# A change to a kernel

A Trainium2 kernel in raw Bass. Each change is traced through the code before it is run; then its result is given, and at the end why.

## The inputs

From the reference program:

~~~python
kernel_name = 'mk_xattn_seq_d1_seqx_r4_a8b0ba'
_drawn_inputs = setup_inputs
def setup_inputs(seed: int=0):
    np.random.seed(seed)
    _w = jnp.asarray
    def _rec_inputs():
        import jax
        import jax.numpy as jnp
        _rk = jax.random.key(seed)
        x = -0.0003929 + 0.9999 * jax.random.normal(jax.random.fold_in(_rk, 1), (1, 2048, 256), jnp.float32)
        _lenS = 2048 - jax.random.randint(jax.random.fold_in(_rk, 7), (1,), 0, max(1, 2048 // 4) + 1, jnp.int32)
        _lenS2 = 1601 - jax.random.randint(jax.random.fold_in(_rk, 8), (1,), 0, max(1, 1601 // 4) + 1, jnp.int32)
        _ctx_1024P = jax.random.normal(jax.random.fold_in(_rk, 11), (1, 16, 256), jnp.float32)
        _ctx_1024c = jax.random.dirichlet(jax.random.fold_in(_rk, 511), 0.3 * jnp.ones((16,), jnp.float32), (1, 1601))
        _ctx_1024t = jnp.einsum('bsk,bkd->bsd', _ctx_1024c, _ctx_1024P)
        _ctx_1024t = _ctx_1024t * jax.lax.rsqrt(jnp.mean(jnp.square(_ctx_1024t)) + 1e-12) * 0.953939
        ctx_1024 = 0.000227908 + 0.99994 * (_ctx_1024t + 0.3 * jax.random.normal(jax.random.fold_in(_rk, 611), (1, 1601, 256), jnp.float32))
        itok_BxS_0_255 = jax.random.randint(jax.random.fold_in(_rk, 12), (1, 2048), 0, 64, jnp.int32)
        return (x, ctx_1024, itok_BxS_0_255)
    x, ctx_1024, itok_BxS_0_255 = _rec_inputs()
    def _L0_xattn_setup():
        import jax, jax.numpy as jnp
        import numpy as np
        import math
        EPS_RMS = 1.1920929e-07
        EPS_DEN = 1e-06
        def rmsnorm(x, gamma):
            ms = jnp.mean(x * x, axis=-1, keepdims=True)
            return x * jax.lax.rsqrt(ms + EPS_RMS) * gamma
        key = jax.random.key(seed)
        ks = jax.random.split(key, 8)
        B, T, K, D = (4, 1024, 64, 256)
        x_tokens = jax.random.normal(ks[0], (B, T, D), dtype=jnp.float32)
        ctx = jax.random.normal(ks[1], (B, K, D), dtype=jnp.float32)
        idx = jnp.sort(jax.random.randint(ks[2], (B, T), 0, K), axis=-1)
        s = 1.0 / math.sqrt(D)
        Wq = jax.random.normal(ks[3], (D, D), dtype=jnp.float32) * s
        Wk = jax.random.normal(ks[4], (D, D), dtype=jnp.float32) * s
        Wv = jax.random.normal(ks[5], (D, D), dtype=jnp.float32) * s
        Wo = jax.random.normal(ks[6], (D, D), dtype=jnp.float32) * s
        return {'x_tokens': x_tokens, 'ctx': ctx, 'ctx_index_per_token': idx, 'gamma_q': jnp.ones((D,), jnp.float32), 'gamma_kv': jnp.ones((D,), jnp.float32), 'Wq': Wq, 'Wk': Wk, 'Wv': Wv, 'Wo': Wo}
    _L0_xattn_all = _L0_xattn_setup()
    _L0_xattn_in = {k: v for k, v in _L0_xattn_all.items() if k in ('gamma_q', 'gamma_kv', 'Wq', 'Wk', 'Wv', 'Wo')}
    del _L0_xattn_all
    return {'x': x, 'ctx_1024': ctx_1024, 'itok_BxS_0_255': itok_BxS_0_255, 'L0_xattn_gamma_q': _L0_xattn_in['gamma_q'], 'L0_xattn_gamma_kv': _L0_xattn_in['gamma_kv'], 'L0_xattn_Wq': _L0_xattn_in['Wq'], 'L0_xattn_Wk': _L0_xattn_in['Wk'], 'L0_xattn_Wv': _L0_xattn_in['Wv'], 'L0_xattn_Wo': _L0_xattn_in['Wo']}
def setup_inputs(seed=0):
    import zlib
    import numpy as np
    out = dict(_drawn_inputs(seed))
    spreads = {'L0_xattn_gamma_q': (1.0, 0.2), 'L0_xattn_gamma_kv': (1.0, 0.2)}
    factors = {}
    for name, (base, spread) in spreads.items():
        noise = np.random.default_rng([zlib.crc32(name.encode()), seed]).standard_normal(out[name].shape)
        drawn = base * np.exp(spread * noise) if base else spread * noise
        out[name] = jnp.asarray(drawn.astype(out[name].dtype))
    for name, factor in factors.items():
        out[name] = (out[name] * factor).astype(out[name].dtype)
    return out
~~~

## The kernel

This version passes the check below. Lines that stand in the diff are not repeated here, as marked.

~~~python
from contextlib import ExitStack
import numpy as np
import concourse.bass as bass
from concourse import mybir
F32 = mybir.dt.float32
F32R = mybir.dt.float32r
I32 = mybir.dt.int32
ALU = mybir.AluOpType
ACT = mybir.ActivationFunctionType
AX_X = mybir.AxisListType.X
P = 128
EPS_RMS = 1.1920929e-07
# ... lines 13 to 27 stand in the diff
    with ExitStack() as stack:
        def sb(name, shape, dt=F32):
            return stack.enter_context(nc.sbuf_tensor(name, shape, dt))
        def sem(name):
            return stack.enter_context(nc.semaphore(name))
        wq = sb("wq", [P, C, D])
        wkv = sb("wkv", [P, C, 2 * D])
        wo = sb("wo", [P, C, D])
        gq = sb("gq", [P, C])
        gkv = sb("gkv", [P, C])
        ident = sb("ident", [P, P])
# ... lines 39 to 61 stand in the diff
        weight = sb("weight", [P, NH])
        total = sb("total", [P, 2 * HEADS])
        total_b = sb("total_b", [P, 2 * HEADS])
        inverse = sb("inverse", [P, 2 * HEADS])
        weight_n = sb("weight_n", [P, NH])
        wv = sb("wv", [P, 2, G])
        part = sb("part", [P, 2, D])
        o = sb("o", [P, 2, 2, D])
# ... lines 70 to 78 stand in the diff
        ps_k = stack.enter_context(nc.psum_tensor("ps_k", [P, G], F32))
# ... lines 80 to 89 stand in the diff
        stored = sem("stored")
# ... lines 91 to 109 stand in the diff
        q_copied = sem("q_copied")
        bound_ready = sem("bound_ready")
        k_picked = sem("k_picked")
        v_picked = sem("v_picked")
        multiplied = sem("multiplied")
        scored = sem("scored")
        weighed = sem("weighed")
        totalled = sem("totalled")
        bounded = sem("bounded")
        inverted = sem("inverted")
        normalised = sem("normalised")
        v_weighed = sem("v_weighed")
        half_summed = sem("half_summed")
        summed = sem("summed")
        turned = sem("turned")
        turned_copied = sem("turned_copied")
# ... lines 126 to 161 stand in the diff
                    sp.wait_ge(q_ready, p - 1)
                sp.dma_start(xt[:, p % 2], x_t_tiles[:, :, p * PAIR:(p + 1) * PAIR]).then_inc(in_x[p % 2], 16)
                sp.dma_start(xs[:, 2 * p:2 * p + 2], x_tiles[:, 2 * p:2 * p + 2]).then_inc(in_x[p % 2], 16)
            def store(p):
# ... lines 166 to 206 stand in the diff
                    reach(act, bound_ready, n)
                    nc.scalar.activation(x_sq[:], xs[:, n], ACT.Square, scale=SQUARE_SCALE,
                                         accum_out=bound[:, n:n + 1]).then_inc(bound_ready, 1)
            def copy_q(p):
                act.wait_ge(q_ready, p + 1)
                reach(act, multiplied, p - 1)
                nc.scalar.activation(q[:, p % 2], ps_qy[:], ACT.Copy).then_inc(q_copied, 1)
            def copy_turned(p):
                act.wait_ge(turned, p + 1)
                reach(act, y_ready, p - 1)
                nc.scalar.activation(o_t[:, p % 2], ps_t[:], ACT.Copy).then_inc(turned_copied, 1)
            def copy_y(p):
# ... lines 219 to 275 stand in the diff
                dve.wait_ge(in_index_rest, 16)
                dve.wait_ge(in_index, 16)
                nc.vector.memset(far_k[:], 0.0).then_inc(far_cleared, 1)
                nc.vector.memset(far_v[:], 0.0).then_inc(far_cleared, 1)
# ... lines 280 to 313 stand in the diff
                add_far(ps_k, far_k, p, k_picked, p + 1, far_k_joined)
                nc.vector.tensor_tensor(prod[:].rearrange(by_pair, a=2, j=NEIGHBOURS),
                                        ps_k[:].rearrange(by_pair, a=2, j=NEIGHBOURS),
                                        q[:, p % 2].unsqueeze(2).to_broadcast([P, 2, NEIGHBOURS, D]),
                                        ALU.mult).then_inc(multiplied, 1)
                dve.wait_ge(multiplied, p + 1)
                reach(dve, weighed, p)
                nc.vector.tensor_reduce(score[:], prod[:].rearrange("p (n d) -> p n d", d=HD), AX_X,
                                        ALU.add).then_inc(scored, 1)
                dve.wait_ge(scored, p + 1)
                nc.vector.scalar_tensor_tensor(out=weight[:], in0=score[:], scalar=0.0, in1=score[:], op0=ALU.max,
                                               op1=ALU.mult).then_inc(weighed, 1)
                dve.wait_ge(weighed, p + 1)
                nc.vector.tensor_reduce(total[:].rearrange("p (a h) -> p a h", a=2),
                                        weight[:].rearrange("p (a j h) -> p a h j", a=2, j=NEIGHBOURS), AX_X,
                                        ALU.add).then_inc(totalled, 1)
                dve.wait_ge(totalled, p + 1)
                dve.wait_ge(bound_ready, 2 * p + 2)
                nc.vector.scalar_tensor_tensor(out=total_b[:].rearrange("p (a h) -> p a h", a=2),
                                               in0=bound[:, 2 * p:2 * p + 2].unsqueeze(2).to_broadcast([P, 2, HEADS]),
                                               scalar=BOUND * EPS_RMS,
                                               in1=total[:].rearrange("p (a h) -> p a h", a=2), op0=ALU.add,
                                               op1=ALU.max).then_inc(bounded, 1)
                dve.wait_ge(bounded, p + 1)
                nc.vector.reciprocal(inverse[:], total_b[:]).then_inc(inverted, 1)
                dve.wait_ge(inverted, p + 1)
                nc.vector.tensor_tensor(weight_n[:].rearrange("p (a j h) -> p a j h", a=2, j=NEIGHBOURS),
# ... lines 341 to 346 stand in the diff
                add_far(ps_v, far_v, p, v_picked, p + 1, far_v_joined)
                nc.vector.tensor_tensor(wv[:, p % 2].rearrange("p (n d) -> p n d", d=HD),
# ... lines 349 to 370 stand in the diff
                w = wv[:, p % 2].rearrange(by_pair_pool, a=2, j=NEIGHBOURS)
                nc.gpsimd.tensor_tensor(part[:], w[:, :, 0], w[:, :, 1], ALU.add).then_inc(half_summed, 1)
                pool.wait_ge(half_summed, p + 1)
                reach(pool, turned, p - 1)
                nc.gpsimd.tensor_tensor(o[:, p % 2], part[:], w[:, :, 2], ALU.add).then_inc(summed, 1)
            def add_x(p):
                pool.wait_ge(y_copied, p + 1)
# ... lines 378 to 406 stand in the diff
                if p == 0:
                    pe.wait_ge(wq_ready, C)
                reach(pe, q_copied, p)
                reach(pe, y_copied, p - 3)
                for a in range(2):
                    for c in range(C):
                        last = nc.tensor.matmul(ps_qy[:, a], xt[:, p % 2, c, a * P:(a + 1) * P], wq[:, c],
# ... lines 414 to 425 stand in the diff
                for a in range(2):
                    for c in range(C):
                        last = nc.tensor.transpose(ps_t[:, c, a * P:(a + 1) * P], o[:, p % 2, a, c * P:(c + 1) * P], ident[:])
                last.then_inc(turned, 1)
            def project_out(p):
                pe.wait_ge(turned_copied, p + 1)
                pe.wait_ge(q_copied, min(p + 4, PAIRS))
                reach(pe, y_copied, p)
                if p == 0:
                    pe.wait_ge(in_o, 16)
                for a in range(2):
                    for c in range(C):
                        last = nc.tensor.matmul(ps_qy[:, a], o_t[:, p % 2, c, a * P:(a + 1) * P], wo[:, c],
                                                start=c == 0, stop=c == C - 1)
                last.then_inc(y_ready, 1)
# ... lines 441 to 484 stand in the diff
        "x_t": x[0].T,
        "ctx": ctx,
        "ctx_t": ctx.T,
        "index_row": index,
        "index_cols": index.reshape(P, -1),
        "gamma_q": np.asarray(L0_xattn_gamma_q).reshape(-1, P).T,
        "gamma_kv": np.asarray(L0_xattn_gamma_kv).reshape(-1, P).T,
        "wq_t": np.asarray(L0_xattn_Wq).T,
        "wkv_t": np.concatenate([np.asarray(L0_xattn_Wk).T, np.asarray(L0_xattn_Wv).T], axis=1),
        "wo_t": np.asarray(L0_xattn_Wo).T,
    }
    arrays = {name: np.ascontiguousarray(a) for name, a in arrays.items()}
    nc = bacc.Bacc("TRN2", target_bir_lowering=False, num_devices=1)
    args = {n: nc.dram_tensor(n, a.shape, mybir.dt.from_np(a.dtype), kind="ExternalInput").ap()
            for n, a in arrays.items()}
    y = nc.dram_tensor("y", x[0].shape, F32, kind="ExternalOutput").ap()
    local_attention(nc, y=y, **args)
    r = run_bass_kernel_spmd(nc, [arrays], core_ids=[0])
    return r.results[0]["y"].reshape(x.shape)
~~~

## The check

Each version is built for the chip and then run in the instruction-level simulator with its race detector on. The run must end, and the outputs must be finite and agree with the reference within bounds. A version can fail by a data race, a semaphore race, a deadlock, NaN or inf, wrong values, a read of memory that it has not written, or a refusal by the build. The simulator fills memory that was never written with NaN and refuses most reads of bytes that still belong to an earlier tile.

## Change 1, to the kernel above

~~~diff
--- before.py
+++ after.py
@@ -13,15 +13,20 @@
 EPS_DEN = 1e-06
 HEADS = 16
 NEIGHBOURS = 3
+KEYS = 1601
+HALF = P // 2
+BLOCKS = -(-(KEYS + 1) // HALF)
+ALIAS = BLOCKS * HALF - 1
+ROWS = BLOCKS * HALF + 2
 def local_attention(nc, x, x_t, ctx, ctx_t, index_row, index_cols, gamma_q, gamma_kv, wq_t, wkv_t, wo_t, y):
     T, D = x.shape
     HD = D // HEADS
     C = D // P
-    BLOCKS = ctx.shape[0] // P
     PAIR = 2 * P
     PAIRS = T // PAIR
     LAST = PAIRS - 1
-    G = 2 * NEIGHBOURS * D
+    ND = NEIGHBOURS * D
+    G = 2 * ND
     NH = 2 * NEIGHBOURS * HEADS
     BOUND = EPS_DEN * HD
     SQUARE_SCALE = (BOUND / D) ** 0.5
@@ -39,23 +44,30 @@
         index_all = sb("index_all", [P, T], I32)
         index_part = sb("index_part", [P, T // P], I32)
         key_int = sb("key_int", [P, 1], I32)
+        key_half = sb("key_half", [P, 1])
         key = sb("key", [P, 1])
+        off_centre = sb("off_centre", [P, T // P])
         reach_part = sb("reach_part", [P, 1])
         reach_max = sb("reach_max", [1, 1])
         beyond = sb("beyond", [1, 1], I32)
-        cx = sb("cx", [P, D])
+        cx = sb("cx", [P, NEIGHBOURS, D])
         cx_sq = sb("cx_sq", [P, D])
-        cx_t = sb("cx_t", [P, C, P])
-        cx_tg = sb("cx_tg", [P, C, P])
-        norm = sb("norm", [P, 8])
-        scaled = sb("scaled", [P, 2 * D])
-        table_hi = sb("table_hi", [P, 2, D], F32R)
-        table_lo = sb("table_lo", [P, 2, D], F32R)
+        cx_t = sb("cx_t", [P, C, HALF + 2])
+        cx_tg = sb("cx_tg", [P, C, NEIGHBOURS, 2, HALF])
+        sums = sb("sums", [P, NEIGHBOURS])
+        mean = sb("mean", [P, NEIGHBOURS])
+        root = sb("root", [P, NEIGHBOURS])
+        root_inv = sb("root_inv", [P, NEIGHBOURS])
+        ratio = sb("ratio", [P, NEIGHBOURS])
+        root_2 = sb("root_2", [P, NEIGHBOURS])
+        rescale = sb("rescale", [P, NEIGHBOURS])
+        scaled = sb("scaled", [P, 2, ND])
+        table = sb("table", [P, 2, ND], F32R)
         xs = sb("xs", [P, T // P, D])
         xt = sb("xt", [P, 2, C, PAIR])
         x_sq = sb("x_sq", [P, D])
         bound = sb("bound", [P, T // P])
-        onehot = sb("onehot", [P, 2, NEIGHBOURS, PAIR], F32R)
+        onehot = sb("onehot", [P, T], F32R)
         q = sb("q", [P, 2, 2, D])
         prod = sb("prod", [P, G])
         score = sb("score", [P, NH])
@@ -70,9 +82,9 @@
         o_t = sb("o_t", [P, 2, C, PAIR])
         y_sb = sb("y_sb", [P, 2, 2, D])
         far_key = sb("far_key", [P, 1])
-        far_hi = sb("far_hi", [P, 2, D], F32R)
-        far_lo = sb("far_lo", [P, 2, D], F32R)
-        far_onehot = sb("far_onehot", [P, NEIGHBOURS, PAIR], F32R)
+        far_onehot = sb("far_onehot", [P, PAIR], F32R)
+        far_alias = sb("far_alias", [P, PAIR])
+        far_index = sb("far_index", [P, PAIR])
         far_start = sb("far_start", [P, 2])
         far_k = sb("far_k", [P, PAIRS, G])
         far_v = sb("far_v", [P, PAIRS, G])
@@ -80,10 +92,13 @@
         ps_v = stack.enter_context(nc.psum_tensor("ps_v", [P, G], F32))
         ps_qy = stack.enter_context(nc.psum_tensor("ps_qy", [P, 2, D], F32))
         ps_t = stack.enter_context(nc.psum_tensor("ps_t", [P, C, PAIR], F32))
-        in_table = sem("in_table")
+        in_index_part = sem("in_index_part")
+        in_cx = sem("in_cx")
+        in_cx_t = sem("in_cx_t")
         in_index = sem("in_index")
         in_index_rest = sem("in_index_rest")
-        in_index_part = sem("in_index_part")
+        in_k = sem("in_k")
+        in_v = sem("in_v")
         in_q = sem("in_q")
         in_o = sem("in_o")
         in_x = [sem("in_x_even"), sem("in_x_odd")]
@@ -91,19 +106,25 @@
         ident_zero = sem("ident_zero")
         ident_ready = sem("ident_ready")
         key_int_ready = sem("key_int_ready")
+        key_half_ready = sem("key_half_ready")
         key_ready = sem("key_ready")
+        off_centre_ready = sem("off_centre_ready")
         part_max_ready = sem("part_max_ready")
         part_max_turned = sem("part_max_turned")
         max_ready = sem("max_ready")
         beyond_ready = sem("beyond_ready")
         wq_ready = sem("wq_ready")
         cx_tg_ready = sem("cx_tg_ready")
-        cx_summed = sem("cx_summed")
-        norm_step = sem("norm_step")
+        rows_squared = sem("rows_squared")
+        mean_ready = sem("mean_ready")
         root_ready = sem("root_ready")
-        kv_ready = sem("kv_ready")
+        root_inv_ready = sem("root_inv_ready")
+        ratio_ready = sem("ratio_ready")
+        root_2_ready = sem("root_2_ready")
+        rescale_ready = sem("rescale_ready")
+        projected = sem("projected")
         scaled_ready = sem("scaled_ready")
-        hi_ready = sem("hi_ready")
+        rounded = sem("rounded")
         table_ready = sem("table_ready")
         onehot_ready = sem("onehot_ready")
         q_ready = sem("q_ready")
@@ -126,36 +147,64 @@
         y_ready = sem("y_ready")
         y_copied = sem("y_copied")
         finished = sem("finished")
+        last_half_summed = sem("last_half_summed")
+        last_summed = sem("last_summed")
+        last_turned = sem("last_turned")
+        last_turned_copied = [sem("last_turned_copied_0"), sem("last_turned_copied_1")]
+        last_y_ready = sem("last_y_ready")
+        last_finished = sem("last_finished")
         far_in = sem("far_in")
         far_cleared = sem("far_cleared")
         far_key_ready = sem("far_key_ready")
-        far_cx_tg = sem("far_cx_tg")
-        far_cx_summed = sem("far_cx_summed")
-        far_norm_step = sem("far_norm_step")
-        far_root = sem("far_root")
-        far_kv = sem("far_kv")
+        far_alias_ready = sem("far_alias_ready")
+        far_clamped = sem("far_clamped")
+        far_index_ready = sem("far_index_ready")
+        far_cx_tg_ready = sem("far_cx_tg_ready")
+        far_rows_squared = sem("far_rows_squared")
+        far_mean_ready = sem("far_mean_ready")
+        far_root_ready = sem("far_root_ready")
+        far_root_inv_ready = sem("far_root_inv_ready")
+        far_ratio_ready = sem("far_ratio_ready")
+        far_root_2_ready = sem("far_root_2_ready")
+        far_rescale_ready = sem("far_rescale_ready")
+        far_projected = sem("far_projected")
         far_scaled = sem("far_scaled")
-        far_hi_ready = sem("far_hi_ready")
+        far_rounded = sem("far_rounded")
         far_table_ready = sem("far_table_ready")
         far_onehot_ready = sem("far_onehot_ready")
         far_picked = sem("far_picked")
         far_added = sem("far_added")
         far_k_joined = sem("far_k_joined")
         far_v_joined = sem("far_v_joined")
+        near_steps = dict(tg=cx_tg_ready, squared=rows_squared, mean=mean_ready, root=root_ready,
+                          root_inv=root_inv_ready, ratio=ratio_ready, root_2=root_2_ready, rescale=rescale_ready,
+                          projected=projected, scaled=scaled_ready, rounded=rounded, table=table_ready)
+        far_steps = dict(tg=far_cx_tg_ready, squared=far_rows_squared, mean=far_mean_ready, root=far_root_ready,
+                         root_inv=far_root_inv_ready, ratio=far_ratio_ready, root_2=far_root_2_ready,
+                         rescale=far_rescale_ready, projected=far_projected, scaled=far_scaled, rounded=far_rounded,
+                         table=far_table_ready)
         block = stack.enter_context(nc.Block())
         x_tiles = x.rearrange("(n p) d -> p n d", p=P)
         y_tiles = y.rearrange("(n p) d -> p n d", p=P)
         x_t_tiles = x_t.rearrange("(c p) t -> p c t", p=P)
         ctx_t_tiles = ctx_t.rearrange("(c p) k -> p c k", p=P)
+        wkv_t_tiles = wkv_t.rearrange("(c p) n -> p c n", p=P)
+        ctx3 = bass.AP(tensor=ctx.tensor, offset=ctx.offset, ap=[[D, BLOCKS * HALF], [D, NEIGHBOURS], [1, D]])
+        TABLE_STEPS = 2 * NEIGHBOURS
+        FAR_LOADS = 3 * 16
         def reach(eng, semaphore, value):
             if not isinstance(value, int) or value > 0:
                 eng.wait_ge(semaphore, value)
+        BANK = 512
+        last_t = ps_k[:, 0:D].rearrange("p (c t) -> p c t", c=C)
+        last_y = [ps_k[:, BANK:BANK + D], ps_k[:, 2 * BANK:2 * BANK + D]]
         @block.sync
         def _(sp):
-            sp.dma_start(cx_t[:], ctx_t_tiles[:, :, 0:P]).then_inc(in_table, 16)
-            sp.dma_start(gkv[:], gamma_kv).then_inc(in_table, 16)
             sp.dma_start(index_part[:], index_cols).then_inc(in_index_part, 16)
-            sp.dma_start(wkv[:], wkv_t.rearrange("(c p) n -> p c n", p=P)).then_inc(in_table, 16)
+            sp.dma_start(cx[0:HALF], ctx3[0:HALF]).then_inc(in_cx, 16)
+            sp.dma_start(cx[HALF:P], ctx3[0:HALF]).then_inc(in_cx, 16)
+            sp.dma_start(wkv[:, :, 0:D], wkv_t_tiles[:, :, 0:D]).then_inc(in_k, 16)
+            sp.dma_start(wq[:], wq_t.rearrange("(c p) n -> p c n", p=P)).then_inc(in_q, 16)
             def load(p):
                 if p >= 2:
                     sp.wait_ge(in_x[p % 2], 32 * (p // 2))
@@ -166,41 +215,65 @@
                 sp.wait_ge(finished, p + 1)
                 sp.dma_start(y_tiles[:, 2 * p:2 * p + 2], xs[:, 2 * p:2 * p + 2]).then_inc(stored, 16)
             load(0)
+            sp.dma_start(wkv[:, :, D:2 * D], wkv_t_tiles[:, :, D:2 * D]).then_inc(in_v, 16)
             load(1)
+            sp.dma_start(index_all[:, PAIR:T], index_row[:, PAIR:T].broadcast_to([P, T - PAIR])).then_inc(in_index_rest, 16)
+            sp.dma_start(wo[:], wo_t.rearrange("(c p) n -> p c n", p=P)).then_inc(in_o, 16)
             sp.wait_ge(beyond_ready, 1)
             is_beyond = sp.value_load(beyond[0:1, 0:1], min_val=0, max_val=1)
             with sp.If(is_beyond > 0):
+                sp.wait_ge(in_cx, 32)
+                sp.wait_ge(in_cx_t, 32)
                 with sp.Fori(1, BLOCKS) as b:
-                    sp.wait_ge(table_ready, 1)
-                    sp.wait_ge(far_table_ready, b)
-                    sp.dma_start(cx_t[:], ctx_t_tiles[:, :, bass.ds(b * P, P)]).then_inc(far_in, 16)
-                    sp.dma_start(cx[:], ctx[bass.ds(b * P, P), :]).then_inc(far_in, 16)
-            for p in range(PAIRS + 2):
+                    sp.wait_ge(far_table_ready, (b - 1) * TABLE_STEPS + 1)
+                    sp.dma_start(cx_t[:], ctx_t_tiles[:, :, bass.ds(b * HALF, HALF + 2)]).then_inc(far_in, 16)
+                    sp.dma_start(cx[0:HALF], ctx3[bass.ds(b * HALF, HALF)]).then_inc(far_in, 16)
+                    sp.dma_start(cx[HALF:P], ctx3[bass.ds(b * HALF, HALF)]).then_inc(far_in, 16)
+                sp.wait_ge(far_table_ready, (BLOCKS - 1) * TABLE_STEPS + 1)
+                sp.dma_start(cx_t[:], ctx_t_tiles[:, :, 0:HALF + 2]).then_inc(far_in, 16)
+                sp.dma_start(cx[0:HALF], ctx3[0:HALF]).then_inc(far_in, 16)
+                sp.dma_start(cx[HALF:P], ctx3[0:HALF]).then_inc(far_in, 16)
+            for p in range(PAIRS):
                 if p + 2 <= LAST:
                     load(p + 2)
-                if p >= 2:
-                    store(p - 2)
-            sp.wait_ge(stored, 16 * PAIRS)
+                if p >= 1:
+                    store(p - 1)
+            for a in range(2):
+                sp.wait_ge(last_finished, a + 1)
+                n = 2 * LAST + a
+                sp.dma_start(y_tiles[:, n], xs[:, n]).then_inc(stored, 16)
+            sp.wait_ge(stored, 16 * (PAIRS + 1))
         @block.scalar
         def _(act):
+            act.dma_start(cx_t[:], ctx_t_tiles[:, :, 0:HALF + 2]).then_inc(in_cx_t, 16)
+            act.dma_start(gkv[:], gamma_kv).then_inc(in_cx_t, 16)
+            act.dma_start(gq[:], gamma_q).then_inc(in_q, 16)
             act.dma_start(index_all[:, 0:PAIR], index_row[:, 0:PAIR].broadcast_to([P, PAIR])).then_inc(in_index, 16)
-            act.dma_start(cx[:], ctx[0:P, :]).then_inc(in_table, 16)
-            act.dma_start(wq[:], wq_t.rearrange("(c p) n -> p c n", p=P)).then_inc(in_q, 16)
-            act.dma_start(gq[:], gamma_q).then_inc(in_q, 16)
-            act.dma_start(wo[:], wo_t.rearrange("(c p) n -> p c n", p=P)).then_inc(in_o, 16)
-            act.dma_start(index_all[:, PAIR:T], index_row[:, PAIR:T].broadcast_to([P, T - PAIR])).then_inc(in_index_rest, 16)
-            act.wait_ge(in_table, 64)
-            nc.scalar.activation(cx_sq[:], cx[:], ACT.Square, accum_out=norm[:, 0:1]).then_inc(cx_summed, 1)
-            act.wait_ge(norm_step, 1)
-            nc.scalar.activation(norm[:, 2:3], norm[:, 1:2], ACT.Sqrt).then_inc(root_ready, 1)
+            def row_roots(arrived, count, steps, n):
+                act.wait_ge(arrived, count)
+                for j in range(NEIGHBOURS):
+                    reach(act, steps["squared"], n * NEIGHBOURS + j)
+                    nc.scalar.activation(cx_sq[:], cx[:, j], ACT.Square,
+                                         accum_out=sums[:, j:j + 1]).then_inc(steps["squared"], 1)
+                act.wait_ge(steps["mean"], n + 1)
+                nc.scalar.activation(root[:], mean[:], ACT.Sqrt).then_inc(steps["root"], 1)
+            def round_table(kv, steps, n):
+                for j in range(NEIGHBOURS):
+                    act.wait_ge(steps["scaled"], n * TABLE_STEPS + kv * NEIGHBOURS + j + 1)
+                    nc.scalar.activation(table[:, kv, j * D:(j + 1) * D], scaled[:, kv, j * D:(j + 1) * D],
+                                         ACT.Copy).then_inc(steps["rounded"], 1)
             act.wait_ge(beyond_ready, 1)
             is_beyond = act.value_load(beyond[0:1, 0:1], min_val=0, max_val=1)
             with act.If(is_beyond > 0):
+                act.wait_ge(in_cx, 32)
+                nc.scalar.activation(cx_sq[:, 0:1], cx[:, 0, 0:1], ACT.Square).then_inc(far_rows_squared, 1)
                 with act.Fori(1, BLOCKS) as b:
-                    act.wait_ge(far_in, b * 32)
-                    nc.scalar.activation(cx_sq[:], cx[:], ACT.Square, accum_out=norm[:, 0:1]).then_inc(far_cx_summed, 1)
-                    act.wait_ge(far_norm_step, b * 4 - 3)
-                    nc.scalar.activation(norm[:, 2:3], norm[:, 1:2], ACT.Sqrt).then_inc(far_root, 1)
+                    row_roots(far_in, b * FAR_LOADS, far_steps, b - 1)
+                    round_table(0, far_steps, b - 1)
+                    round_table(1, far_steps, b - 1)
+                act.wait_ge(far_in, BLOCKS * FAR_LOADS)
+                act.wait_ge(far_rows_squared, 1 + (BLOCKS - 1) * NEIGHBOURS)
+            row_roots(in_cx, 32, near_steps, 0)
             def squares(p):
                 act.wait_ge(in_x[p % 2], 32 * (p // 2 + 1))
                 for n in (2 * p, 2 * p + 1):
@@ -219,57 +292,74 @@
                 act.wait_ge(y_ready, p + 1)
                 reach(act, finished, p - 1)
                 nc.scalar.activation(y_sb[:, p % 2], ps_qy[:], ACT.Copy).then_inc(y_copied, 1)
+            round_table(0, near_steps, 0)
             copy_q(0)
             squares(0)
+            round_table(1, near_steps, 0)
             copy_q(1)
             squares(1)
-            for p in range(PAIRS + 2):
+            for p in range(PAIRS + 1):
                 if p >= 2:
                     copy_y(p - 2)
-                if 1 <= p <= PAIRS:
+                if 1 <= p <= LAST:
                     copy_turned(p - 1)
                 if p + 2 <= LAST:
                     copy_q(p + 2)
                     squares(p + 2)
+            act.wait_ge(last_turned, 1)
+            nc.scalar.activation(o_t[:, LAST % 2, :, 0:P], ps_t[:, :, 0:P], ACT.Copy).then_inc(last_turned_copied[0], 1)
         @block.vector
         def _(dve):
-            def scale_context(arrived, count, done):
+            def scale_context(arrived, count, steps):
                 dve.wait_ge(arrived, count)
                 for c in range(C):
-                    nc.vector.tensor_scalar(cx_tg[:, c], cx_t[:, c], gkv[:, c:c + 1], None, ALU.mult).then_inc(done, 1)
-            def invert_norm(summed_rows, rooted, step, count, base):
-                dve.wait_ge(summed_rows, count)
-                nc.vector.tensor_scalar(norm[:, 1:2], norm[:, 0:1], 1.0 / D, EPS_RMS, ALU.mult, ALU.add).then_inc(step, 1)
-                dve.wait_ge(rooted, count)
-                nc.vector.reciprocal(norm[:, 3:4], norm[:, 2:3]).then_inc(step, 1)
-                dve.wait_ge(step, base + 2)
-                nc.vector.scalar_tensor_tensor(out=norm[:, 4:5], in0=norm[:, 3:4], scalar=norm[:, 1:2],
-                                               in1=norm[:, 2:3], op0=ALU.mult, op1=ALU.add).then_inc(step, 1)
-                dve.wait_ge(step, base + 3)
-                nc.vector.reciprocal(norm[:, 5:6], norm[:, 4:5]).then_inc(step, 1)
-                dve.wait_ge(step, base + 4)
-            def build_table(projected, scaled, hi, lo, scaled_done, hi_done, done, count):
-                dve.wait_ge(projected, count)
-                nc.vector.tensor_scalar(scaled, ps_v[:, 0:2 * D], norm[:, 5:6], 2.0, ALU.mult,
-                                        ALU.mult).then_inc(scaled_done, 1)
-                dve.wait_ge(scaled_done, count)
-                nc.vector.tensor_copy(hi, scaled.rearrange("p (a d) -> p a d", a=2)).then_inc(hi_done, 1)
-                dve.wait_ge(hi_done, count)
-                nc.vector.tensor_tensor(lo, scaled.rearrange("p (a d) -> p a d", a=2), hi.bitcast(F32), ALU.subtract).then_inc(done, 1)
+                    first = cx_t[:, c, 0:HALF]
+                    around = bass.AP(tensor=first.tensor, offset=first.offset,
+                                     ap=[first.ap[0], [1, NEIGHBOURS], [0, 2], [1, HALF]])
+                    nc.vector.tensor_scalar(cx_tg[:, c], around, gkv[:, c:c + 1], None,
+                                            ALU.mult).then_inc(steps["tg"], 1)
+            def invert_norm(steps, n):
+                dve.wait_ge(steps["squared"], (n + 1) * NEIGHBOURS + (steps is far_steps))
+                nc.vector.tensor_scalar(mean[:], sums[:], 1.0 / D, EPS_RMS, ALU.mult, ALU.add).then_inc(steps["mean"], 1)
+                dve.wait_ge(steps["root"], n + 1)
+                nc.vector.reciprocal(root_inv[:], root[:]).then_inc(steps["root_inv"], 1)
+                dve.wait_ge(steps["root_inv"], n + 1)
+                nc.vector.tensor_tensor(ratio[:], mean[:], root_inv[:], ALU.mult).then_inc(steps["ratio"], 1)
+                dve.wait_ge(steps["ratio"], n + 1)
+                nc.vector.tensor_tensor(root_2[:], root[:], ratio[:], ALU.add).then_inc(steps["root_2"], 1)
+                dve.wait_ge(steps["root_2"], n + 1)
+                nc.vector.reciprocal(rescale[:], root_2[:]).then_inc(steps["rescale"], 1)
+                dve.wait_ge(steps["rescale"], n + 1)
+            def fill_table(kv, steps, n):
+                ps = (ps_k, ps_v)[kv]
+                first = n * TABLE_STEPS + kv * NEIGHBOURS
+                for j in range(NEIGHBOURS):
+                    dve.wait_ge(steps["projected"], n * 4 + kv * 2 + j // 2 + 1)
+                    nc.vector.tensor_scalar(scaled[:, kv, j * D:(j + 1) * D], ps[:, j * D:(j + 1) * D],
+                                            rescale[:, j:j + 1], 2.0, ALU.mult, ALU.mult).then_inc(steps["scaled"], 1)
+                for j in range(NEIGHBOURS):
+                    at = slice(j * D, (j + 1) * D)
+                    dve.wait_ge(steps["rounded"], first + j + 1)
+                    nc.vector.tensor_tensor(table[HALF:P, kv, at], scaled[HALF:P, kv, at],
+                                            table[HALF:P, kv, at].bitcast(F32), ALU.subtract).then_inc(steps["table"], 1)
             dve.wait_ge(in_index_part, 16)
-            nc.vector.tensor_reduce(reach_part[:], index_part[:], AX_X, ALU.max).then_inc(part_max_ready, 1)
-            scale_context(in_table, 64, cx_tg_ready)
-            dve.wait_ge(in_q, 32)
-            for c in range(C):
-                nc.vector.tensor_scalar(wq[:, c], wq[:, c], gq[:, c:c + 1], None, ALU.mult).then_inc(wq_ready, 1)
+            nc.vector.tensor_scalar(off_centre[:], index_part[:], -(HALF - 1) / 2, None, ALU.add).then_inc(off_centre_ready, 1)
+            dve.wait_ge(off_centre_ready, 1)
+            nc.vector.tensor_reduce(reach_part[:], off_centre[:], AX_X, ALU.max,
+                                    apply_absolute_value=True).then_inc(part_max_ready, 1)
             dve.wait_ge(key_int_ready, 1)
-            nc.vector.tensor_copy(key[:], key_int[:]).then_inc(key_ready, 1)
+            nc.vector.tensor_scalar(key_half[:], key_int[:], float(HALF), -float(HALF), ALU.is_ge,
+                                    ALU.mult).then_inc(key_half_ready, 1)
+            dve.wait_ge(key_half_ready, 1)
+            nc.vector.tensor_tensor(key[:], key_int[:], key_half[:], ALU.add).then_inc(key_ready, 1)
             dve.wait_ge(part_max_turned, 1)
             nc.vector.tensor_reduce(reach_max[:], ps_t[0:1, 0, 0:P], AX_X, ALU.max).then_inc(max_ready, 1)
             dve.wait_ge(max_ready, 1)
-            nc.vector.tensor_scalar(beyond[:], reach_max[:], float(P - 2), None, ALU.is_gt).then_inc(beyond_ready, 1)
-            invert_norm(cx_summed, root_ready, norm_step, 1, 0)
-            build_table(kv_ready, scaled[:], table_hi[:], table_lo[:], scaled_ready, hi_ready, table_ready, 1)
+            nc.vector.tensor_scalar(beyond[:], reach_max[:], float(HALF // 2), None, ALU.is_gt).then_inc(beyond_ready, 1)
+            dve.wait_ge(key_ready, 1)
+            def find(first, end):
+                nc.vector.tensor_scalar(onehot[:, first:end], index_all[:, first:end], key[:, 0:1], None,
+                                        ALU.is_equal).then_inc(onehot_ready, 1)
             dve.wait_ge(beyond_ready, 1)
             is_beyond = dve.value_load(beyond[0:1, 0:1], min_val=0, max_val=1)
             with dve.If(is_beyond > 0):
@@ -280,34 +370,46 @@
                 nc.vector.tensor_copy(far_key[:], key[:]).then_inc(far_key_ready, 1)
                 dve.wait_ge(far_cleared, 2)
                 dve.wait_ge(far_key_ready, 1)
-                nc.vector.memset(far_start[:, 0:1], 0.0).then_inc(far_added, 2)
+                nc.vector.memset(far_start[:, 0:1], 0.0).then_inc(far_added, 1)
                 nc.vector.memset(far_start[:, 1:2], 0.0).then_inc(far_table_ready, 1)
                 with dve.Fori(1, BLOCKS) as b:
-                    scale_context(far_in, b * 32, far_cx_tg)
-                    nc.vector.tensor_scalar(far_key[:], far_key[:], float(P), None, ALU.add).then_inc(far_key_ready, 1)
+                    scale_context(far_in, b * FAR_LOADS, far_steps)
+                    nc.vector.tensor_scalar(far_key[:], far_key[:], float(HALF), None, ALU.add).then_inc(far_key_ready, 1)
                     dve.wait_ge(far_key_ready, b + 1)
-                    invert_norm(far_cx_summed, far_root, far_norm_step, b, b * 4 - 4)
-                    build_table(far_kv, scaled[:], far_hi[:], far_lo[:], far_scaled, far_hi_ready, far_table_ready, b)
+                    invert_norm(far_steps, b - 1)
+                    fill_table(0, far_steps, b - 1)
+                    fill_table(1, far_steps, b - 1)
                     with dve.Fori(0, PAIRS) as p:
-                        for j in range(NEIGHBOURS):
-                            nc.vector.tensor_scalar(far_onehot[:, j], index_all[:, bass.ds(p * PAIR, PAIR)],
-                                                    far_key[:, 0:1], float(1 - j), ALU.subtract,
-                                                    ALU.is_equal).then_inc(far_onehot_ready, 1)
+                        pair_index = index_all[:, bass.ds(p * PAIR, PAIR)]
+                        nc.vector.tensor_scalar(far_alias[:], pair_index, -1.0, ALIAS + 1.0, ALU.is_equal,
+                                                ALU.mult).then_inc(far_alias_ready, 1)
+                        dve.wait_ge(far_alias_ready, (b - 1) * PAIRS + p + 1)
+                        nc.vector.scalar_tensor_tensor(out=far_index[:], in0=pair_index, scalar=KEYS + 1.0,
+                                                       in1=far_alias[:], op0=ALU.min, op1=ALU.add).then_inc(far_index_ready, 1)
+                        dve.wait_ge(far_index_ready, (b - 1) * PAIRS + p + 1)
+                        nc.vector.tensor_scalar(far_onehot[:], far_index[:], far_key[:, 0:1], None,
+                                                ALU.is_equal).then_inc(far_onehot_ready, 1)
                         dve.wait_ge(far_picked, (b - 1) * PAIRS + p + 1)
-                        nc.vector.tensor_tensor(far_k[:, bass.ds(p, 1)].rearrange("p a g -> p (a g)"),
-                                                far_k[:, bass.ds(p, 1)].rearrange("p a g -> p (a g)"), ps_k[:],
-                                                ALU.add).then_inc(far_added, 1)
-                        nc.vector.tensor_tensor(far_v[:, bass.ds(p, 1)].rearrange("p a g -> p (a g)"),
-                                                far_v[:, bass.ds(p, 1)].rearrange("p a g -> p (a g)"), ps_v[:],
-                                                ALU.add).then_inc(far_added, 1)
-                dve.wait_ge(far_added, 2 + 2 * PAIRS * (BLOCKS - 1))
+                        for far, ps in ((far_k, ps_k), (far_v, ps_v)):
+                            at = far[:, bass.ds(p, 1)].rearrange("p a g -> p (a g)")
+                            nc.vector.tensor_tensor(at, at, ps[:], ALU.add).then_inc(far_added, 1)
+                dve.wait_ge(far_added, 1 + 2 * PAIRS * (BLOCKS - 1))
+                dve.wait_ge(far_in, BLOCKS * FAR_LOADS)
+            scale_context(in_cx_t, 32, near_steps)
+            dve.wait_ge(in_q, 32)
+            for c in range(C):
+                nc.vector.tensor_scalar(wq[:, c], wq[:, c], gq[:, c:c + 1], None, ALU.mult).then_inc(wq_ready, 1)
+            dve.wait_ge(in_index, 16)
+            find(0, PAIR)
+            invert_norm(near_steps, 0)
+            fill_table(0, near_steps, 0)
             by_pair = "p (a j d) -> p a j d"
             def add_far(ps, far, p, before, count, done):
                 with dve.If(is_beyond > 0):
                     dve.wait_ge(before, count)
                     nc.vector.tensor_tensor(ps[:], ps[:], far[:, p], ALU.add).then_inc(done, 1)
                     dve.wait_ge(done, p + 1)
-            def attend(p):
+            def score_keys(p):
                 dve.wait_ge(k_picked, p + 1)
                 dve.wait_ge(q_copied, p + 1)
                 reach(dve, scored, p)
@@ -341,6 +443,7 @@
                                         weight[:].rearrange("p (a j h) -> p a j h", a=2, j=NEIGHBOURS),
                                         inverse[:].rearrange("p (a h) -> p a h", a=2).unsqueeze(2).to_broadcast([P, 2, NEIGHBOURS, HEADS]),
                                         ALU.mult).then_inc(normalised, 1)
+            def weigh_values(p):
                 dve.wait_ge(normalised, p + 1)
                 dve.wait_ge(v_picked, p + 1)
                 reach(dve, summed, p - 1)
@@ -349,22 +452,35 @@
                                         ps_v[:].rearrange("p (n d) -> p n d", d=HD),
                                         weight_n[:].unsqueeze(2).to_broadcast([P, NH, HD]),
                                         ALU.mult).then_inc(v_weighed, 1)
-            for p in range(PAIRS):
-                attend(p)
+            score_keys(0)
+            fill_table(1, near_steps, 0)
+            dve.wait_ge(in_index_rest, 16)
+            find(PAIR, T)
+            weigh_values(0)
+            for p in range(1, PAIRS):
+                score_keys(p)
+                weigh_values(p)
+            w = wv[:, LAST % 2].rearrange(by_pair, a=2, j=NEIGHBOURS)
+            dve.wait_ge(v_weighed, PAIRS)
+            dve.wait_ge(summed, LAST)
+            dve.wait_ge(turned, LAST - 1)
+            for a in range(2):
+                nc.vector.tensor_tensor(part[:, a], w[:, a, 0], w[:, a, 1], ALU.add).then_inc(last_half_summed, 1)
+                dve.wait_ge(last_half_summed, a + 1)
+                nc.vector.tensor_tensor(o[:, LAST % 2, a], part[:, a], w[:, a, 2], ALU.add).then_inc(last_summed, 1)
+            dve.wait_ge(last_turned, 2)
+            nc.vector.tensor_copy(o_t[:, LAST % 2, :, P:PAIR], last_t[:]).then_inc(last_turned_copied[1], 1)
+            for a in range(2):
+                dve.wait_ge(last_y_ready, a + 1)
+                n = 2 * LAST + a
+                nc.vector.tensor_tensor(xs[:, n], xs[:, n], last_y[a], ALU.add).then_inc(last_finished, 1)
         @block.gpsimd
         def _(pool):
+            nc.gpsimd.memset(ident[:], 0.0).then_inc(ident_zero, 1)
             nc.gpsimd.iota(key_int[:], [[0, 1]], base=0, channel_multiplier=1).then_inc(key_int_ready, 1)
-            nc.gpsimd.memset(ident[:], 0.0).then_inc(ident_zero, 1)
             pool.wait_ge(ident_zero, 1)
             nc.gpsimd.affine_select(out=ident[:], in_=ident[:], compare_op=ALU.not_equal, fill=1.0, base=0,
                                     pattern=[[-1, P]], channel_multiplier=1).then_inc(ident_ready, 1)
-            pool.wait_ge(key_ready, 1)
-            def find(p):
-                pool.wait_ge(in_index if p == 0 else in_index_rest, 16)
-                reach(pool, v_picked, p - 1)
-                for j in range(NEIGHBOURS):
-                    nc.gpsimd.tensor_scalar(onehot[:, p % 2, j], index_all[:, p * PAIR:(p + 1) * PAIR], key[:, 0:1],
-                                            float(1 - j), ALU.subtract, ALU.is_equal).then_inc(onehot_ready, 1)
             def sum_neighbours(p):
                 pool.wait_ge(v_weighed, p + 1)
                 reach(pool, summed, p)
@@ -378,29 +494,31 @@
                 nc.gpsimd.tensor_tensor(xs[:, 2 * p:2 * p + 2], xs[:, 2 * p:2 * p + 2], y_sb[:, p % 2],
                                         ALU.add).then_inc(finished, 1)
             by_pair_pool = "p (a j d) -> p a j d"
-            find(0)
-            find(1)
-            for p in range(PAIRS + 2):
-                if 1 <= p <= PAIRS:
+            for p in range(PAIRS + 1):
+                if 1 <= p <= LAST:
                     sum_neighbours(p - 1)
-                if p + 2 <= LAST:
-                    find(p + 2)
                 if p >= 2:
                     add_x(p - 2)
         @block.tensor
         def _(pe):
-            def project_context(ready, count, done):
-                pe.wait_ge(ready, count)
-                for c in range(C):
-                    last = nc.tensor.matmul(ps_v[:, 0:2 * D], cx_tg[:, c], wkv[:, c], start=c == 0, stop=c == C - 1)
-                last.then_inc(done, 1)
-            def pick(ps, onehots, hi, lo, which):
+            def project_context(kv, steps, n):
+                ps = (ps_k, ps_v)[kv]
+                pe.wait_ge(steps["tg"], (n + 1) * C)
+                for j in range(NEIGHBOURS):
+                    for c in range(C):
+                        rows = cx_tg[:, c, j].rearrange("p a v -> p (a v)")
+                        last = nc.tensor.matmul(ps[:, j * D:(j + 1) * D], rows, wkv[:, c, kv * D:(kv + 1) * D],
+                                                start=c == 0, stop=c == C - 1)
+                    if j > 0:
+                        last.then_inc(steps["projected"], 1)
+            def pick(ps, onehots, kv):
                 for a in range(2):
-                    for j in range(NEIGHBOURS):
-                        at = (a * NEIGHBOURS + j) * D
-                        rows = onehots[:, j, a * P:(a + 1) * P]
-                        nc.tensor.matmul(ps[:, at:at + D], rows, hi[:, which], start=True, stop=False)
-                        last = nc.tensor.matmul(ps[:, at:at + D], rows, lo[:, which], start=False, stop=True)
+                    at = a * ND
+                    while at < (a + 1) * ND:
+                        end = min((a + 1) * ND, (at // BANK + 1) * BANK)
+                        last = nc.tensor.matmul(ps[:, at:end], onehots[:, a * P:(a + 1) * P],
+                                                table[:, kv, at - a * ND:end - a * ND], start=True, stop=True)
+                        at = end
                 return last
             def project_q(p):
                 pe.wait_ge(in_x[p % 2], 32 * (p // 2 + 1))
@@ -414,12 +532,12 @@
                                                 start=c == 0, stop=c == C - 1)
                 last.then_inc(q_ready, 1)
             def pick_keys(p):
-                pe.wait_ge(onehot_ready, NEIGHBOURS * (p + 1))
+                pe.wait_ge(onehot_ready, 1 if p == 0 else 2)
                 reach(pe, multiplied, p)
-                pick(ps_k, onehot[:, p % 2], table_hi, table_lo, 0).then_inc(k_picked, 1)
+                pick(ps_k, onehot[:, p * PAIR:(p + 1) * PAIR], 0).then_inc(k_picked, 1)
             def pick_values(p):
                 reach(pe, v_weighed, p)
-                pick(ps_v, onehot[:, p % 2], table_hi, table_lo, 1).then_inc(v_picked, 1)
+                pick(ps_v, onehot[:, p * PAIR:(p + 1) * PAIR], 1).then_inc(v_picked, 1)
             def turn(p):
                 pe.wait_ge(summed, p + 1)
                 reach(pe, turned_copied, p)
@@ -441,44 +559,65 @@
             pe.wait_ge(part_max_ready, 1)
             pe.wait_ge(ident_ready, 1)
             nc.tensor.transpose(ps_t[0:1, 0, 0:P], reach_part[:], ident[:]).then_inc(part_max_turned, 1)
-            project_context(cx_tg_ready, C, kv_ready)
-            project_q(0)
             pe.wait_ge(beyond_ready, 1)
             is_beyond = pe.value_load(beyond[0:1, 0:1], min_val=0, max_val=1)
+            pe.wait_ge(in_k, 16)
             with pe.If(is_beyond > 0):
+                pe.wait_ge(in_v, 16)
                 with pe.Fori(1, BLOCKS) as b:
-                    pe.wait_ge(far_added, (b - 1) * (2 * PAIRS) + 2)
-                    pe.wait_ge(table_ready, 1)
-                    project_context(far_cx_tg, b * C, far_kv)
-                    pe.wait_ge(far_table_ready, b + 1)
+                    pe.wait_ge(far_added, (b - 1) * (2 * PAIRS) + 1)
+                    project_context(0, far_steps, b - 1)
+                    project_context(1, far_steps, b - 1)
                     with pe.Fori(0, PAIRS) as p:
-                        pe.wait_ge(far_onehot_ready, ((b - 1) * PAIRS + p) * NEIGHBOURS + NEIGHBOURS)
-                        pe.wait_ge(far_added, ((b - 1) * PAIRS + p) * 2 + 2)
-                        pick(ps_k, far_onehot, far_hi, far_lo, 0)
-                        pick(ps_v, far_onehot, far_hi, far_lo, 1).then_inc(far_picked, 1)
-                pe.wait_ge(far_added, 2 + 2 * PAIRS * (BLOCKS - 1))
-            pe.wait_ge(table_ready, 1)
+                        pe.wait_ge(far_table_ready, b * TABLE_STEPS + 1)
+                        pe.wait_ge(far_onehot_ready, (b - 1) * PAIRS + p + 1)
+                        pe.wait_ge(far_added, ((b - 1) * PAIRS + p) * 2 + 1)
+                        pick(ps_k, far_onehot, 0)
+                        pick(ps_v, far_onehot, 1).then_inc(far_picked, 1)
+                pe.wait_ge(far_added, 1 + 2 * PAIRS * (BLOCKS - 1))
+            project_context(0, near_steps, 0)
+            project_q(0)
+            pe.wait_ge(table_ready, NEIGHBOURS)
             pick_keys(0)
+            pe.wait_ge(in_v, 16)
+            project_context(1, near_steps, 0)
+            project_q(1)
+            pe.wait_ge(table_ready, TABLE_STEPS)
             pick_values(0)
-            project_q(1)
-            for p in range(PAIRS + 2):
+            for p in range(PAIRS):
                 if p >= 2:
                     project_out(p - 2)
                 if p + 1 <= LAST:
                     pick_keys(p + 1)
-                if 1 <= p <= PAIRS:
+                if 1 <= p <= LAST:
                     turn(p - 1)
                 if p + 2 <= LAST:
                     project_q(p + 2)
                 if p + 1 <= LAST:
                     pick_values(p + 1)
+            project_out(LAST - 1)
+            pe.wait_ge(turned_copied, LAST)
+            pe.wait_ge(multiplied, PAIRS)
+            for a in range(2):
+                pe.wait_ge(last_summed, a + 1)
+                for c in range(C):
+                    to = ps_t[:, c, 0:P] if a == 0 else last_t[:, c]
+                    last = nc.tensor.transpose(to, o[:, LAST % 2, a, c * P:(c + 1) * P], ident[:])
+                last.then_inc(last_turned, 1)
+            for a in range(2):
+                pe.wait_ge(last_turned_copied[a], 1)
+                for c in range(C):
+                    last = nc.tensor.matmul(last_y[a], o_t[:, LAST % 2, c, a * P:(a + 1) * P], wo[:, c],
+                                            start=c == 0, stop=c == C - 1)
+                last.then_inc(last_y_ready, 1)
 def kernel(x, ctx_1024, itok_BxS_0_255, L0_xattn_gamma_q, L0_xattn_gamma_kv, L0_xattn_Wq, L0_xattn_Wk, L0_xattn_Wv,
            L0_xattn_Wo):
     import concourse.bacc as bacc
     from concourse.bass_utils import run_bass_kernel_spmd
     x = np.asarray(x)
     ctx = np.asarray(ctx_1024)[0]
-    ctx = np.pad(ctx, ((0, -len(ctx) % P), (0, 0)))
+    zeros = np.zeros((ROWS - len(ctx) - 2, ctx.shape[1]), ctx.dtype)
+    ctx = np.concatenate([zeros[:1], ctx, zeros, ctx[:1]])
     index = np.asarray(itok_BxS_0_255)
     arrays = {
         "x": x[0],
~~~

### Trace

1. The diff in order.
 - Constants: KEYS 1601, HALF 64, BLOCKS = ceil(1602/64) = 26, ALIAS 1663, ROWS 1666. G = 2*768 = 1536.
 - SBUF: `cx` [P,3,D], `cx_t` [P,C,66], `cx_tg` [P,C,3,2,64], one `table` [P,2,768] F32R, `onehot` [P,T]; `far_hi`/`far_lo` go.
 - Semaphores: per-step sets, near and far; `last_*`.
 - sync: loads reordered, far loop, stores to PAIRS-1, two last stores.
 - scalar: `row_roots`, `round_table`. vector: `scale_context`, `invert_norm`, `fill_table`, `find`, a tail. gpsimd: `find` removed. tensor: `project_context` per kv, `pick` split at banks, a tail in ps_k.
 - host: ctx is one zero row, 1601 rows, zeros, then ctx row 0.

2. Host rows: `zeros` has 1666-1601-2 = 63 rows; total 1+1601+63+1 = 1666 = ROWS. Row r+1 is key r. Table row v holds padded rows v..v+2, i.e. keys v-1, v, v+1. Index 0 has key -1 = zero row. The last block b=25 reads columns 1600..1665, 66 columns, in bounds. `ctx3[ds(1600,64)]` reads to row 1663+2 = 1665, in bounds. ALIAS row 1663 holds padded 1663, 1664, 1665 = zero, zero, ctx row 0, so index -1 finds neighbours -2, -1, 0. Indices drawn are 0..63.

3. `beyond`: max |index-31.5| is at most 31.5 and the test is `> HALF // 2` = 32. So 0..63 gives 0, and all five `If` bodies are skipped. Index 64 gives 32.5, which enters the far path. `reach_part` is 0.5-grained and exact in fp32 through the transpose. The near path therefore decides the values; the far path must still build.

4. Near loads. `in_cx` 32 from sync (two halves); `in_cx_t` 32 from scalar (`cx_t`, `gkv`); `in_k` 16; `in_q` 32 (`wq` sync, `gq` scalar); `in_v` 16; each wait takes the full total. `ctx3` has overlapping source rows, which a DMA source may have. The destination `cx[0:HALF]` is [64,3,256], the shapes agree.

5. `scale_context`: `around` is built from `first.ap[0]`, then [1,3],[0,2],[1,64], offset that of `cx_t[:, c, 0:64]`; out `cx_tg[:, c]` is [P,3,2,64]. Element (j,a,v) reads column v+j, up to 65. Scalar `gkv[:, c:c+1]` is [P,1]. tg ends at 2 = C, which `pe.wait_ge(steps["tg"], (n + 1) * C)` matches. `rows` rearranges contiguous 2*64 to 128 columns: partitions 0..63 and 64..127 both hold table rows 0..63, as `key` does (v, or v-64 for v ≥ 64). `tensor_scalar` on `key_int` with is_ge 64, mult -64 gives 0 or -64; good.

6. `row_roots` near: `reach(squared, j)` for j=1,2 serialises `cx_sq`. squared ends at 3; `invert_norm` waits for 3 + (near_steps is far_steps = False) = 3. mean at 1, root at 1. root_2 = root + mean/root ≈ 2·root, `rescale` = 1/root_2, then times 2.0 in `fill_table`: 1/root. Each link waits on its own semaphore. `sums` is three columns with separate writes. ACT order: `act.wait_ge(beyond_ready)` precedes this but needs only index_part, ident and PE's transpose; no cycle.

7. PE near: `project_context(0)`: ps_k columns 0..767, three groups j=0 (cols 0-255, bank 0), j=1 (256-511, bank 0), j=2 (512-767, bank 1). Increments occur only for j=1 and j=2. `fill_table` waits for kv*2 + j//2 + 1: j=0 → 1, j=1 → 1, j=2 → 2; kv=1 → 3, 3, 4. So bank 0 is read only after both its groups. Group j=1's start clears bank 0's bits after group j=0 finished, data kept. Bank 1 is written while bank 0 is read: distinct banks. The matmul operand `wkv` is F32, stationary `cx_tg` F32.

8. `fill_table`/`round_table`: scaled 1..3, ACT rounds all 128 partitions into F32R `table`, DVE then replaces partitions 64..127 with scaled minus hi. DVE waits rounded first+j+1, and rounded counts kv*3+j+1 since ACT runs kv 0 before kv 1; first = kv*3. The in-place read and write of `table[HALF:P]` are on one instruction, both inputs starting at partition 64, the same quadrant. Table then holds hi below and lo above; the one-hot has two ones per token, summing hi+lo. `table` is written on 64 lower rows by ACT only; PE's `table_ready` ≥3 follows DVE's tensor_tensor, which waited on `rounded`: transitively ordered. Output of the subtract is F32R, rounded; the earlier `lo` was too.

9. Deadlock between ACT and DVE/PE: ACT runs round_table(0), copy_q(0) (needs `q_ready` 1), squares(0), round_table(1), copy_q(1). DVE: fill_table(0), score_keys(0) (needs k_picked, q_copied 1, bound_ready 2), fill_table(1). PE: project_context(0), project_q(0), table_ready 3, pick_keys(0), in_v, project_context(1), project_q(1) (reach q_copied 1), table_ready 6, pick_values(0). project_q(0) needs wq_ready and in_x, DVE scales wq before its find. score_keys(0) waits for nothing from PE after pick_keys(0). fill_table(1) needs projected 3, 4, which PE issues without DVE. copy_q(1) needs q_ready 2. No cycle.

10. PSUM reuse: pick_keys(0) writes ps_k over the projection. DVE's last read of ps_k is the scaled step; table_ready 3 comes after it in ordered waits (scaled → rounded → table). ps_v likewise with 6. `pick` splits: a=0: 0-512, 512-768; a=1: 768-1024, 1024-1536. The two writes in bank 1 are each start/stop complete, disjoint columns. N is ≤512. Table columns at-a*768: a=1: 0..256, 256..768. Correct.

11. `onehot_ready`: find(0,256) →1, find(256,2048) →2; DVE writes `in_index`, `in_index_rest` waited. pick_keys(p≥1) waits 2, and PE's later pick_values needs nothing more. `index_all` I32 with fp32 key pointer scalar: converted. DVE completes in order on the same semaphore; disjoint column ranges. pick_keys(1) needs onehot 2, which DVE does after fill_table(1); fine. DVE `weigh_values(0)` needs v_picked.

12. Loop, PAIRS = 8, LAST 7. PE p=0: pick_keys(1), project_q(2) with reach q_copied 2, pick_values(1). p=2: project_out(0): turned_copied 1, q_copied min(4,8). ACT at p=1: copy_turned(0), copy_q(3) → 4. PE's project_q(3) came at p=1; order holds. p=7: project_out(5), turn(6). Then project_out(6) waits turned_copied 7, y_copied 6. ACT p=7: copy_y(5), copy_turned(6); p=8: copy_y(6). GpSimd p=7: sum_neighbours(6), add_x(5); p=8: add_x(6). sync stores 0..6 in p=1..7 (`store(p-1)`); finished reaches 7.

 Sync order: at p=1, load(3) then store(0); load(p) waits q_ready p-1, e.g. load(7) at p=5 needs q_ready 6, PE's project_q(5) at p=3; project_q(6) at p=4 needs load(6), issued at p=4 after store(2) at p=3 needing finished 3. finished 3 = add_x(2), from project_out(2) at PE p=4, which precedes project_q(6) in PE's body. load(7) follows store(3) at p=4: finished 4 = project_out(3) at PE p=5, before project_q(7) at p=5. project_out(3) needs q_copied min(7,8)=7: project_q(6) at PE p=4, needs load(6), needs store(2): satisfied. project_out(2) needs q_copied 6: project_q(5), load(5) after store(1). GpSimd add_x(3) at p=5 follows sum_neighbours(4), which needs v_weighed 5: pick_values(4) at PE p=3. ACT at p=5: copy_y(3), after copy_q(6) at p=4. No cycle.

13. Tail. DVE: part/o for a, waits v_weighed 8, summed 7 (GpSimd's last `part` read), turned 6 (o slot 1 free, last user pair 5). PE: multiplied 8 frees ps_k for DVE's product read; turned_copied 7 frees ps_t. a=0 → ps_t[:, c, 0:128], a=1 → last_t in ps_k bank 0. ACT copies o_t[:,1,:,0:P], after last_turned 1; o_t slot 1's last reader is project_out(5), and ACT has waited y_ready 7 in copy_y(6). DVE's o_t copy waits last_turned 2, later than PE's project_out(6), issued before on an in-order PE: does that give the detector order? PE's increments are on matmuls that complete in program order.
 ps_t bank: [P,2,256] is one bank; a=0's transposes are read by ACT while a=1 writes ps_k bank 0. last_y is banks 1 and 2. last_y[0] group in bank 1 and last_y[1] in bank 2: DVE reads bank 1 while PE writes bank 2. ACT's wait on last_turned 1 while PE may raise it to 2: monotone, same engine. xs tile 14, 15 written by DVE: x loaded under in_x[1]; DVE's knowledge comes through bound_ready 16 (ACT waited in_x and read). Stored 16*(7+2)=16*9, the wait's 16*(PAIRS+1)=144.

14. Far path semaphores: far_rows_squared: ACT 1 dummy, so invert_norm waits (n+1)*3+1; but `reach(act, steps["squared"], n*3+j)` waits one less, so for far it allows the previous square unfinished on `cx_sq`. Only same-engine WAW on a scratch, and the path is untaken by the drawn data. far_table_ready 1 + 6 per block; PE waits b*6+1. far_added 1+16 per block, matched.

15. Removed table_lo/hi, far_hi/lo: 8 KiB freed against 6 KiB `table`; `onehot` 12 KiB to 8 KiB. far_onehot shrinks 3 to 1 KiB, far_alias/far_index add 2. `cx` +2, scaled +4, cx_tg +2 KiB. Net is a shrink. Semaphores rise to 86.

16. Weighing: every near wait equals the increments its producers make, PSUM reuse is ordered, and the loops end. The riskiest new access is the ps_k reuse in the tail, closed by `pe.wait_ge(multiplied, PAIRS)`, and `o_t` written by DVE behind `last_turned` 2. A residue of doubt stays with transitive ordering under the detector and the hand-built `around` pattern. The forecast is a pass.

Verdict before the run: it passes the check (chance of passing: 77 in 100).

### Result

The version passed the check.

## Why change 1 passed

A near version failed with a data race:

~~~text
RaceCondition: Serialization hazard (Pool instruction with Q7 core 4 writing SBUF partitions 64-79 then Pool instruction with Q7 core 0 writing SBUF partitions 64-79): the earlier instruction is Pool instruction #5 and engine Pool is only synchronized with Pool instructions through #4 when the current instruction issues; two Q7 cores both reading, or both writing, the same 16 SBUF partitions at the same time can corrupt data and hang the Pool engine (seen on trn2 hardware). Make the Pool engine wait for the earlier instruction's completion before it issues the current one.
Earlier instruction:
[cut]
~~~

From that version to this one:

~~~diff
--- before.py
+++ after.py
@@ -45,4 +45,5 @@
         index_part = sb("index_part", [P, T // P], I32)
         key_int = sb("key_int", [P, 1], I32)
+        key_half = sb("key_half", [P, 1])
         key = sb("key", [P, 1])
         off_centre = sb("off_centre", [P, T // P])
@@ -106,4 +107,5 @@
         ident_ready = sem("ident_ready")
         key_int_ready = sem("key_int_ready")
+        key_half_ready = sem("key_half_ready")
         key_ready = sem("key_ready")
         off_centre_ready = sem("off_centre_ready")
@@ -293,6 +295,6 @@
             round_table(0, near_steps, 0)
             copy_q(0)
+            squares(0)
             round_table(1, near_steps, 0)
-            squares(0)
             copy_q(1)
             squares(1)
@@ -346,6 +348,9 @@
             nc.vector.tensor_reduce(reach_part[:], off_centre[:], AX_X, ALU.max,
                                     apply_absolute_value=True).then_inc(part_max_ready, 1)
-            dve.wait_ge(key_int_ready, 2)
-            nc.vector.tensor_copy(key[:], key_int[:]).then_inc(key_ready, 1)
+            dve.wait_ge(key_int_ready, 1)
+            nc.vector.tensor_scalar(key_half[:], key_int[:], float(HALF), -float(HALF), ALU.is_ge,
+                                    ALU.mult).then_inc(key_half_ready, 1)
+            dve.wait_ge(key_half_ready, 1)
+            nc.vector.tensor_tensor(key[:], key_int[:], key_half[:], ALU.add).then_inc(key_ready, 1)
             dve.wait_ge(part_max_turned, 1)
             nc.vector.tensor_reduce(reach_max[:], ps_t[0:1, 0, 0:P], AX_X, ALU.max).then_inc(max_ready, 1)
@@ -473,6 +478,5 @@
         def _(pool):
             nc.gpsimd.memset(ident[:], 0.0).then_inc(ident_zero, 1)
-            nc.gpsimd.iota(key_int[0:HALF], [[0, 1]], base=0, channel_multiplier=1).then_inc(key_int_ready, 1)
-            nc.gpsimd.iota(key_int[HALF:P], [[0, 1]], base=0, channel_multiplier=1).then_inc(key_int_ready, 1)
+            nc.gpsimd.iota(key_int[:], [[0, 1]], base=0, channel_multiplier=1).then_inc(key_int_ready, 1)
             pool.wait_ge(ident_zero, 1)
             nc.gpsimd.affine_select(out=ident[:], in_=ident[:], compare_op=ALU.not_equal, fill=1.0, base=0,
~~~

The easiest place to break was the second copy of the key numbers on partitions 64-127. The passing version fills it with one `nc.gpsimd.iota(key_int[:], ...)` from partition 0. VectorE then subtracts 64 on the upper half through `key_half`, behind `dve.wait_ge(key_half_ready, 1)`.

The near version used two iotas, one on `key_int[HALF:P]`. Q7 cores are counted from an operand's start partition, so there core 0 writes partitions 64-79. The Pool instruction before both iotas, `nc.gpsimd.memset(ident[:], 0.0)`, starts at partition 0 and writes 64-79 with core 4. No wait stood between. The message names exactly core 4 then core 0 on 64-79. The earlier instruction, #5, is likely that memset: the first iota covers partitions 0-63 only.

The deciding rule comes from the message: two cores writing the same 16 partitions need a wait for the earlier completion. The tiles differ; the clash is over cores and partitions, not bytes. The GPSIMD page adds that consecutive Pool instructions are no barrier between cores.

In the passing version the memset, the iota and `affine_select` all start at partition 0, so each partition group keeps its core even though no Pool wait separates the memset from the iota, and `pool.wait_ge(ident_zero, 1)` waits for the memset, not for the iota. The later Pool instructions shown also start at 0.

The diff holds a second repair that the message does not report. In the near version ACT ran `round_table(1, near_steps, 0)` before `squares(0)`. DVE's `score_keys(0)` waits for `bound_ready` 2, which `squares(0)` raises, before `fill_table(1, near_steps, 0)` gives `round_table` its input. By the code that order is a deadlock, and the swap removes it. Chip behaviour of this version: not run.

The trace in hindsight. The outcome was right, but no step checked the Pool core map; step 5 checked only that `key` holds the right values.

Step 15 is false at "`onehot` 12 KiB to 8 KiB": the old [P, 2, 3, 256] of 4 bytes is 6 KiB. So "Net is a shrink" is false too: the printed shape changes add 7,816 bytes per partition.

Step 6 is false at "needs only index_part, ident and PE's transpose": DVE also passes `dve.wait_ge(key_int_ready, 1)` and the `key_half_ready` wait before computing `beyond`. No cycle follows.

Step 9 is false at "which PE issues without DVE": `project_context(1, ...)` waits for DVE's `cx_tg_ready`, and `pick_keys(0)` before it waits for `table_ready` 3 and `onehot_ready` 1. DVE raises all of these before `fill_table(1)`, so the conclusion stands.

The pass settles, for the simulator, the `around` pattern and the transitive ordering doubts of step 16. The far blocks built, but the drawn indices skip them: not run.

To carry over. When a Pool instruction is split or moved to a different start partition, recount which Q7 core serves each 16 partitions and compare with neighbouring Pool instructions not separated by a wait, even on different tiles.
